# A change to a kernel

A Trainium2 kernel in Tile. Each change is traced through the code before it is run; then its result is given, and at the end why.

## The inputs

From the reference program:

~~~python
kernel_name = 'mk_cond_seq_d1_seqx_r2_beb6f3'
def setup_inputs(seed: int=0):
    np.random.seed(seed)
    _w = jnp.asarray
    def _rec_inputs():
        import jax
        import jax.numpy as jnp
        _rk = jax.random.key(seed)
        x = 1.648e-05 + 1 * jax.random.normal(jax.random.fold_in(_rk, 1), (2, 2048, 576), jnp.float32)
        _lenS = 2048 - jax.random.randint(jax.random.fold_in(_rk, 7), (2,), 0, max(1, 2048 // 4) + 1, jnp.int32)
        _lenS2 = 2048 - jax.random.randint(jax.random.fold_in(_rk, 8), (2,), 0, max(1, 2048 // 4) + 1, jnp.int32)
        cond_1152 = 0.00914911 + 1.00357 * jax.random.normal(jax.random.fold_in(_rk, 11), (2, 576), jnp.float32)
        return (x, cond_1152)
    x, cond_1152 = _rec_inputs()
    def _L0_cond_setup():
        import jax, jax.numpy as jnp
        import numpy as np
        HID = 576
        HEADS = 16
        HD = HID // HEADS
        MLP = int(HID * 4.0)
        def _ln(x, eps, gamma=None, beta=None):
            mu = jnp.mean(x, axis=-1, keepdims=True)
            var = jnp.mean(jnp.square(x - mu), axis=-1, keepdims=True)
            y = (x - mu) / jnp.sqrt(var + eps)
            if gamma is not None:
                y = y * gamma + beta
            return y
        key = jax.random.key(seed)
        ks = jax.random.split(key, 12)
        B, N, C = (8, 512, HID)
        s = lambda k, *sh: jax.random.normal(k, sh, dtype=jnp.float32) * 0.02
        return {'x': jax.random.normal(ks[0], (B, N, C), dtype=jnp.float32), 'c': jax.random.normal(ks[1], (B, C), dtype=jnp.float32), 'w_qkv': s(ks[2], C, 3 * C), 'b_qkv': jnp.zeros((3 * C,), jnp.float32), 'w_proj': s(ks[3], C, C), 'b_proj': jnp.zeros((C,), jnp.float32), 'qn_g': jnp.ones((HD,), jnp.float32), 'qn_b': jnp.zeros((HD,), jnp.float32), 'kn_g': jnp.ones((HD,), jnp.float32), 'kn_b': jnp.zeros((HD,), jnp.float32), 'w1': s(ks[4], C, MLP), 'b1': jnp.zeros((MLP,), jnp.float32), 'w2': s(ks[5], MLP, C), 'b2': jnp.zeros((C,), jnp.float32), 'w_ada': s(ks[6], C, 6 * C), 'b_ada': jnp.zeros((6 * C,), jnp.float32)}
    _L0_cond_all = _L0_cond_setup()
    _L0_cond_in = {k: v for k, v in _L0_cond_all.items() if k in ('w_qkv', 'b_qkv', 'w_proj', 'b_proj', 'qn_g', 'qn_b', 'kn_g', 'kn_b', 'w1', 'b1', 'w2', 'b2', 'w_ada', 'b_ada')}
    del _L0_cond_all
    return {'x': x, 'cond_1152': cond_1152, 'L0_cond_w_qkv': _L0_cond_in['w_qkv'], 'L0_cond_b_qkv': _L0_cond_in['b_qkv'], 'L0_cond_w_proj': _L0_cond_in['w_proj'], 'L0_cond_b_proj': _L0_cond_in['b_proj'], 'L0_cond_qn_g': _L0_cond_in['qn_g'], 'L0_cond_qn_b': _L0_cond_in['qn_b'], 'L0_cond_kn_g': _L0_cond_in['kn_g'], 'L0_cond_kn_b': _L0_cond_in['kn_b'], 'L0_cond_w1': _L0_cond_in['w1'], 'L0_cond_b1': _L0_cond_in['b1'], 'L0_cond_w2': _L0_cond_in['w2'], 'L0_cond_b2': _L0_cond_in['b2'], 'L0_cond_w_ada': _L0_cond_in['w_ada'], 'L0_cond_b_ada': _L0_cond_in['b_ada']}
~~~

## The kernel

This version passes the check below. Parts that the changes do not touch are left out, as marked.

~~~python
from contextlib import ExitStack, contextmanager
import concourse.bass as bass
import concourse.tile as tile
from concourse import mybir
from concourse.masks import make_identity
from concourse._compat import with_exitstack
F32 = mybir.dt.float32
F32R = mybir.dt.float32r
I32 = mybir.dt.int32
AF = mybir.ActivationFunctionType
ALU = mybir.AluOpType
AX = mybir.AxisListType
PSUM = bass.MemoryType.PSUM
P = 128
BOUND = 32.0
FULL = 4
NKC = FULL + 1
DIMS = 32
@with_exitstack
def dit_block(
    ctx: ExitStack,
    tc: tile.TileContext,
    x: bass.AP,
    cond_t: bass.AP,
    w_qkv: bass.AP,
    b_qkv: bass.AP,
    w_proj: bass.AP,
    b_proj: bass.AP,
    qn_g: bass.AP,
    qn_b: bass.AP,
    kn_g: bass.AP,
    kn_b: bass.AP,
    w1: bass.AP,
    b1_t: bass.AP,
    w2: bass.AP,
    b2: bass.AP,
    w_ada: bass.AP,
    b_ada: bass.AP,
    b_ada_t: bass.AP,
    out: bass.AP,
):
    nc = tc.nc
    B, N, C = x.shape
    MLP = w1.shape[1]
    HD = qn_g.shape[0]
    H = C // HD
    NT = N // P
    NPAIR = H // 2
    HALF = C // 2
    BLK = 512
    NBLK = N // BLK
    TPB = BLK // P
    NF = MLP // P
    HV = HD + 1
    NQK = 2 * C // P
    SCALE = HD**-0.5
    const = ctx.enter_context(tc.tile_pool(name="const", bufs=1))
    dram = ctx.enter_context(tc.tile_pool(name="dram", bufs=1, space=bass.MemoryType.DRAM))
    psum = {}
    @contextmanager
    def psum_pools():
        with (
            tc.tile_pool(name="ps_s", bufs=3, space=PSUM) as psum["s"],
            tc.tile_pool(name="ps_a", bufs=1, space=PSUM) as psum["a"],
        ):
            yield
    turns = {}
    def s_tile():
        if "next" in turns:
            turns["next"] = (turns["next"] - 1) % 4
            return psum["s"].tile([P, 2, 512], F32, tag=f"s{turns['next']}", name="s")
        return psum["s"].tile([P, 2, 512], F32, tag="s", name="s")
    def bank():
        return psum["b"].tile([P, 512], F32, tag="b", name="b") if "b" in psum else s_tile()[:, 0, :]
    def acc_tile():
        return psum["a"].tile([P, 512], F32, tag="acc", name="acc")
    def opened(name, bufs=1, side="left"):
        stack = ExitStack()
        pool = stack.enter_context(tc.tile_pool(name=name, bufs=bufs, side=side, reuse_waits="tile"))
        return pool, stack.close
    def opened_psum(**bufs):
        stack = ExitStack()
        for n, count in bufs.items():
            psum[n] = stack.enter_context(
                tc.tile_pool(name=f"ps_{n}", bufs=count, space=PSUM, reuse_waits="tile")
            )
        def close():
            stack.close()
            for n in bufs:
                del psum[n]
        return close
    def load_rows(dst, w):
        nc.sync.dma_start(out=dst[:, 0:4, :], in_=w[0:512, :].rearrange("(k p) f -> p k f", p=P))
        for r0 in (0, 64):
            nc.sync.dma_start(out=dst[r0 : r0 + 64, 4, :], in_=w[512:576, :])
    def halves(ap):
        return ap.rearrange("p (a f) -> p a f", a=2)
    ident = const.tile([P, P], F32, name="ident")
    make_identity(nc, ident)
    eps6 = const.tile([P, 1], F32, name="eps6")
    nc.gpsimd.memset(eps6, 1e-6)
    eps5 = const.tile([P, 1], F32, name="eps5")
    nc.gpsimd.memset(eps5, 1e-5)
    small_sb = const.tile([1, 1], I32, name="small_sb")
    vector_in_order = tc.manual_schedule(engines={mybir.EngineType.DVE})
    vector_in_order.__enter__()
    mod = const.tile([P, 4, NKC, B], F32, name="mod")
    gate_dram = dram.tile([4, B, C], F32, name="gate_dram")
    sil = const.tile([P, NKC, 32], F32, name="sil")
    PART = 320
    def gate_rows(pool, which, b):
        g = pool.tile([P, C], F32, name=f"gate_{which}_{b}")
        nc.sync.dma_start(out=g, in_=gate_dram[which, b, :].partition_broadcast(P))
        return g
    def ada_weights(pool, pair):
        was = [pool.tile([P, NKC, C], F32, name="wa") for _ in pair]
        ws_in = [w_ada[:, j * C : (j + 1) * C] for j in pair]
        for wa, w in zip(was, ws_in):
            nc.sync.dma_start(out=wa[0:64, FULL, :], in_=w[512:576, :])
        for k in (0, 2):
            for wa, w in zip(was, ws_in):
                nc.sync.dma_start(
                    out=wa[:, k : k + 2, :],
                    in_=w[0:512, :].rearrange("(p k) f -> p k f", k=FULL)[:, k : k + 2, :],
                )
        return was
    def ada_rows(was):
        ps = bank()[:, :PART]
        for k in range(NKC):
            kk = P if k < FULL else 64
            for c in range(4):
                i, a = divmod(c, 2)
                nc.tensor.matmul(
                    ps[32 * c : 32 * c + 32, :],
                    sil[:kk, k, :],
                    was[i][:kk, k, 256 * a : 256 * a + PART],
                    start=(k == 0),
                    stop=(k == FULL),
                )
        return ps
    def row_parts(pair):
        for c in range(4):
            i, a = divmod(c, 2)
            n = 256 if a == 0 else PART
            yield i, slice(32 * c, 32 * c + B), slice(256 * a, 256 * a + n), slice(0, n)
    def feature_biases(pool, pair, queue):
        bb = pool.tile([P, PART], F32, name="fb", bufs=1)
        nc.gpsimd.memset(bb, 0.0)
        for i, r, f, n in row_parts(pair):
            b_j = b_ada[pair[i] * C : (pair[i] + 1) * C]
            queue.dma_start(out=bb[r, n], in_=b_j[f].partition_broadcast(B))
        return bb
    def feature_rows(pool, was, bb, ps=None):
        nc.vector.tensor_scalar_add(bb[0:64, :], bb[0:64, :], 1.0)
        ps = ada_rows(was) if ps is None else ps
        rows = pool.tile([P, 384], F32, name="rows", bufs=1)
        nc.vector.tensor_tensor(rows[:, :PART], ps, bb, ALU.add)
        nc.vector.tensor_tensor(rows[:, PART:], ps[:, 256:PART], bb[:, 256:PART], ALU.add)
        return rows
    def features(rows, whichs):
        tp = bank()[:, :384].rearrange("p (s r) -> p s r", s=3)
        for s in range(3):
            nc.tensor.transpose(tp[:, s, :], rows[:, s * P : (s + 1) * P], ident)
        for a, chunks in enumerate((slice(0, 2), slice(2, 5))):
            for i in range(2):
                n = chunks.stop - chunks.start
                r0 = 32 * (2 * i + a)
                nc.vector.tensor_copy(mod[:, whichs[i], chunks, :], tp[:, :n, r0 : r0 + B])
    def gate_biases(pool, pair, bias_ins):
# ... lines 170 to 208 left out
    with psum_pools(), tc.tile_pool(name="ada", bufs=2) as ada:
# ... lines 210 to 240 left out
        turned = s_tile()
# ... lines 242 to 278 left out
    def transposed(src, tail, apart=False):
        ps = s_tile()
        t4, t1 = ps[:, 0, :], (s_tile() if apart else ps)[:, 1, :]
# ... lines 282 to 335 left out
    def attention_inputs(b, qk, vt, vv):
        with tc.tile_pool(name=f"a1_{b}", bufs=1) as a1, tc.tile_pool(name=f"a2_{b}", bufs=3) as a2:
# ... lines 338 to 343 left out
            nc.gpsimd.memset(vt[:, NT * H * HV :], 0.0)
# ... lines 345 to 350 left out
            def products(t, xnt):
                for w in range(3):
                    ps = s_tile()
# ... lines 354 to 394 left out
    def attention(b, qk, vt):
        with tc.tile_pool(name=f"b1_{b}", bufs=1) as b1p, tc.tile_pool(name=f"b2_{b}", bufs=2) as b2p:
# ... lines 397 to 404 left out
            def by_feature(n, p, blk, dst, g):
# ... lines 406 to 410 left out
                tp = s_tile()[:, 0, :]
# ... lines 412 to 426 left out
            def largest(p, step):
# ... lines 428 to 431 left out
                ps = s_tile()
# ... lines 433 to 442 left out
            def shifted_q(p, qb):
                st = stage["m", qb % 2]
                nc.vector.tensor_reduce(
                    st[:, :, :, HD], maxima.pop((p, qb)), AX.X, ALU.max, negate=True
# ... lines 447 to 450 left out
            def scores(p, qt, kc):
                ps = s_tile()
# ... lines 453 to 460 left out
            def values(p, acc, pt, kc):
                for h in range(2):
                    v0 = (kc * H + 2 * p + h) * HV
                    nc.tensor.matmul(
                        acc[64 * h : 64 * h + 64, :],
                        vt[:, v0 : v0 + 64],
# ... lines 467 to 470 left out
            def finish(p, qb, acc):
                ot = b2p.tile([P, BLK], F32, name="ot")
                nc.scalar.copy(ot, acc)
                tp = s_tile()[:, 0, :]
# ... lines 475 to 493 left out
            for p in range(NPAIR):
                behind = None
                for s in range(steps):
# ... lines 497 to 506 left out
                    if kc == 0:
                        acc = acc_tile()
                    behind = (acc, pt, kc)
# ... lines 510 to 513 left out
    def projection(b, qk):
        with tc.tile_pool(name=f"c1_{b}", bufs=1) as c1, tc.tile_pool(name=f"c2_{b}", bufs=3) as c2:
# ... lines 516 to 529 left out
            for t in range(NT):
# ... lines 531 to 534 left out
                ps = s_tile()
# ... lines 536 to 546 left out
    def block_of_any():
        gains_by_partition()
        with tc.tile_pool(name="ada_later", bufs=2) as ada:
# ... lines 550 to 552 left out
        with tc.tile_pool(name="qkv", bufs=1) as qkvp:
            for b in range(B):
                qk = qkvp.tile([P, 2, NT, C], F32, name="qk")
                vt = qkvp.tile([P, NT * H * HV + 64 - HV], F32, name="vt")
                vv = vt[:, 0 : NT * H * HV].rearrange("p (t h e) -> p t h e", t=NT, h=H)
                attention_inputs(b, qk, vt, vv)
                attention(b, qk, vt)
                projection(b, qk)
        with tc.tile_pool(name="m1", bufs=1) as m1, tc.tile_pool(name="m2", bufs=2) as m2:
# ... lines 562 to 589 left out
            for n in range(B * NBLK):
                b, blk = divmod(n, NBLK)
                x1, xnt = nxt
                for f2 in range(NF // 2):
                    ps = s_tile()
# ... lines 595 to 605 left out
                for i in range(TPB):
                    ps = s_tile()
# ... lines 608 to 621 left out
    def head_rows(first, count=HD):
        at = first
        while at < first + count:
            n = min(P - at % P, first + count - at)
            yield at // P, at % P, at - first, n
            at += n
    def block_of_small():
        xs = {}
        def token_tiles(count, width=C, squares=1):
            pool, close = opened("xs", side="right")
            more = [pool.tile([P, width], F32, name=f"xt{i}") for i in range(count - 1)]
# ... lines 633 to 644 left out
        vt = kv.tile([P, NT * H * HV + 64 - HV], F32, name="vt")
        vv = vt[:, 0 : NT * H * HV].rearrange("p (t h e) -> p t h e", t=NT, h=H)
# ... lines 647 to 664 left out
        nc.gpsimd.memset(vt[:, NT * H * HV :], 0.0)
# ... lines 666 to 678 left out
        def rows_chosen(work):
            at = {i: work.tile([P, P], F32, name=f"sel{i}") for i in range(2)}
            for sel in at.values():
                nc.gpsimd.memset(sel, 0.0)
            nc.vector.tensor_copy(
                at[0][0:DIMS, :].rearrange("p (i d) -> p i d", d=DIMS),
                ident[0:DIMS, 0:DIMS].unsqueeze(1).to_broadcast([DIMS, 4, DIMS]),
            )
            for i in range(4):
                nc.vector.tensor_copy(
                    at[1][DIMS : 2 * DIMS, 32 * i : 32 * i + 16].rearrange("p (d r) -> p d r", r=4),
                    ident[DIMS : 2 * DIMS, DIMS:HD].unsqueeze(2).to_broadcast([DIMS, 4, 4]),
                )
            return at
        def gains_by_row(at):
            ps = s_tile()[:, 0, 0:8]
            for i, sel in at.items():
# ... lines 696 to 837 left out
        def tile_loaded(src, queue):
            xt = xs["tiles"].pop(0)
            xs["tiles"].append(xt)
# ... lines 841 to 848 left out
        def squares_turned(xt, queue, squares=None):
# ... lines 850 to 852 left out
            xs["count"] = xs.get("count", 0) + 1
            turned = dram.tile([C, P], F32, name=f"turned{xs['count']}")
# ... lines 855 to 887 left out
        def inputs(b, weights, making, work, xnts, turned, loaded):
# ... lines 889 to 910 left out
            def by_feature(t, w0=0, w1=2, ready=True, queue=nc.sync):
# ... lines 912 to 926 left out
                if t in key_blocks and w1 == 2:
                    taken.append(take_k_block(*key_blocks[t]))
            def product(w, t, ps=None, steps=(0, 1)):
                ps = ps or s_tile()
# ... lines 931 to 957 left out
            def begun(t):
                if t + 4 < NT:
                    loaded[t + 4] = tile_loaded(x[b, (t + 4) * P : (t + 5) * P, :], nc.gpsimd)
                if t + 2 < NT and t + 2 not in xnts:
                    xnts[t + 2] = input_loaded(turned.pop(t + 2), nc.gpsimd)
            def turned_ahead(t):
                if t + 3 in loaded:
                    turned[t + 3] = tile_turned(loaded.pop(t + 3), nc.gpsimd)
# ... lines 966 to 984 left out
            def seven_products(w, t0, operands):
# ... lines 986 to 1005 left out
                for group in ((1,), (2, 6), (5, 7), (4, 3)):
                    ps = s_tile()
# ... lines 1008 to 1050 left out
            def features_begun(t):
                if t < NT and t not in xnts:
                    xnts[t] = input_loaded(turned.pop(t), nc.gpsimd, work if t % 4 == 3 else None)
# ... lines 1054 to 1058 left out
            def finishing(w, t0):
# ... lines 1060 to 1075 left out
                def turned_out():
# ... lines 1077 to 1087 left out
                    if w == 1:
                        if t0 % 4 == 2 and t0 < NT - 2:
                            taken.append(take_k_block(t0 - 2, t0 + 2))
                        elif t0 >= NT - 4:
                            taken.append(take_k_block(t0, t0 + 2))
# ... lines 1093 to 1096 left out
            def rows_made():
                slots["now"] += 1
                if taken and slots["due"][0] <= slots["now"]:
                    slots["due"].pop(0)
                    taken.pop(0)()
# ... lines 1102 to 1185 left out
            if b == 0:
                made, ends_made, bias_made, bias_spread, kept, summed = making
                done, modulated = 3, {0, 1, 2}
                rows = {1: tile_normed(loaded.pop(1))}
                ends_made(2)
                rows[2] = tile_normed(loaded.pop(2))
# ... lines 1192 to 1215 left out
            for t in range(NT - 2):
                modulated_ahead(t)
                begun(t)
                if t >= done:
                    q = product(0, t)
                k = product(1, t) if t >= done else two_steps(1, t)
                if t >= done:
                    biased(0, q, t)
                if b == 0 and t == 0:
                    xnts[done] = input_loaded(turned.pop(done), nc.gpsimd)
                    turned_ahead(t + 1)
                turned_ahead(t)
                biased(1, k, t)
                if t > 0:
                    head_scale(t - 1)
                if t >= done:
                    v = product(2, t)
                    biased(2, v, t)
                if b == 0 and t == TPB + 1:
                    kept()
                if b == 0 and t > TPB + 1 and summed:
                    summed.pop(0)()
                if t >= 2:
                    by_feature(t - 2)
                squared(t)
            t0, t1 = NT - 2, NT - 1
            modulated_ahead(t0)
            k0, k1, q0, q1 = (product(w, t) for w in (1, 0) for t in (t0, t1))
            head_scale(t0 - 1)
            by_feature(t0 - 2, ready=False)
            biased(1, k0, t0)
            squared(t0, 1, 2)
            by_feature(t0 - 1, 1, 2, ready=False)
            head_scale(t0, 1, 2)
            biased(1, k1, t1)
            squared(t1, 1, 2)
            by_feature(t0, 1, 2, ready=False)
            head_scale(t1, 1, 2)
            biased(0, q0, t0)
            squared(t0, 0, 1)
            by_feature(t1, 1, 2, ready=False, queue=nc.gpsimd)
            v0 = product(2, t0)
            key_rows = [*taken]
            for do in key_rows[:-2]:
                do()
            head_scale(t0, 0, 1)
            biased(0, q1, t1)
            squared(t1, 0, 1)
            by_feature(t0 - 1, 0, 1, ready=False)
            v1 = product(2, t1)
            head_scale(t1, 0, 1)
            by_feature(t0, 0, 1, ready=False)
            biased(2, v0, t0)
            by_feature(t1, 0, 1, ready=False)
            biased(2, v1, t1)
            taken = key_rows[-2:]
            return taken
        NG = NT // 4
        def attend(b, pool, hooks, key_rows):
            def scores(p, qb, g):
                i, j = p % 2, qb % 2
                pts = []
                for k0 in (2 * g * P, (2 * g + 1) * P):
                    keys = slice(k0, k0 + P)
                    banks = [bank() for _ in range(4)]
                    for k, q, first in (
                        (km[i], qm[j], True),
                        (ke[i].bitcast(F32R), qe[j].bitcast(F32R), False),
                    ):
                        for r0, ps in zip(range(0, P, 32), banks):
                            r = slice(r0, r0 + (DIMS if first else 4 * (HD - DIMS)))
                            nc.tensor.matmul(ps, k[r, keys], q[r, :], start=first, stop=not first)
                    for c in range(2):
                        pt = pool.tile([P, 2, BLK], F32, name="pt", bufs=5)
                        for h in range(2):
                            nc.scalar.activation(pt[:, h, :], banks[2 * c + h], AF.Exp, scale=SCALE)
                        pts.append((pt, k0 // P + c * NT // 2))
                return pts
            def values(p, pts):
                acc = bank()
                for pt, kc in pts:
# ... lines 1297 to 1304 stand in the diff
                        )
                return acc
            def finish(p, qb, ot, den=None):
                if den is None:
                    den = pool.tile([P, BLK], F32, name="den")
                for h in range(2):
                    sums = den_dram[b, p, qb, h, :]
                    nc.sync.dma_start(out=sums.unsqueeze(0), in_=ot[64 * h + HD : 64 * h + HD + 1, :])
                    nc.sync.dma_start(out=den[64 * h : 64 * h + 64, :], in_=sums.partition_broadcast(64))
                def divided(c0=0, c1=BLK):
                    part = slice(c0, c1)
                    nc.vector.reciprocal(den[:, part], den[:, part])
                    nc.vector.tensor_tensor(ot[:, part], ot[:, part], den[:, part], ALU.mult)
                    cols = slice(qb * BLK + c0, qb * BLK + c1)
                    for h in range(2):
                        for c, row, d, n in head_rows((2 * p + h) * HD):
                            for r in (row,) if c < FULL else (row, row + 64):
                                nc.sync.dma_start(
                                    out=held["qo"][r : r + n, c, cols], in_=ot[64 * h + d : 64 * h + d + n, part]
                                )
                return divided
            steps = [(p, qb, g) for p in range(NPAIR) for qb in range(NBLK) for g in range(NG)]
            behind, later = None, [[] for _ in range(13)]
            ended = None
            for p, qb, g in [*steps, (None, None, None)]:
                pts = None if p is None else scores(p, qb, g)
                if (p, qb) == (0, 0) and g < len(key_rows):
                    key_rows[g]()
                if g == 0 and (p, qb) != (NPAIR - 1, NBLK - 1):
                    for i, do in enumerate(take_q(*((p, qb + 1) if qb + 1 < NBLK else (p + 1, 0)))):
                        later[1 + i].append(do)
                if g == 1 and qb == 0 and p + 1 < NPAIR:
                    for i, do in enumerate(take_k(p + 1)):
                        later[3 + NG * i].append(do)
                if behind is not None:
                    bp, bqb, bg, bpts = behind
                    acc = values(bp, bpts)
                    if bg == 0:
                        last = (bp, bqb) == (NPAIR - 1, NBLK - 1)
                        ot = spare[9][:, :BLK] if last else pool.tile([P, BLK], F32, name="ot", bufs=2)
                        nc.vector.tensor_copy(ot, acc)
                    else:
                        nc.vector.tensor_tensor(ot, acc, ot, ALU.add)
                    if p is None:
                        ended = finish(bp, bqb, ot, spare[10][:, :BLK])
                    elif bg == NG - 1:
                        later[2 if bp == NPAIR - 1 else 3].append(finish(bp, bqb, ot))
                if (p, qb, g) in hooks:
                    due = hooks[p, qb, g]() or []
                    later[1] = due[:1] + later[1]
                    later[2] = due[1:] + later[2]
                later.append([])
                for do in later.pop(0):
                    do()
                behind = (p, qb, g, pts)
            for do in [do for group in later for do in group]:
                do()
            return ended
        def paired_weights(b, less=None):
            pool, close = opened("wp", side="right")
            wp = pool.tile([P, FULL, C], F32, name="wp")
            wp4 = pool.tile([P, 1, HALF], F32, name="wp4")
            less_loaded = lambda: nc.sync.dma_start(out=less, in_=w_proj[512:576, HALF:])
            making = [] if less is None else [less_loaded]
            if less is None:
                less = pool.tile([64, HALF], F32, name="wp4_less")
                less_loaded()
            sums = pool.tile([P, 3, 2, HALF], F32, name="wp_sums")
            nc.sync.dma_start(out=wp, in_=w_proj[0:512, :].rearrange("(k p) f -> p k f", p=P))
            last_chunk(wp4, w_proj, 1, HALF)
            gate_pool, close_gate = opened("gate", side="right")
            gate = gate_rows(gate_pool, 0, b)
            left, right = slice(0, HALF), slice(HALF, C)
            tt = nc.vector.tensor_tensor
            scaled = lambda k0: tt(
                wp[:, k0 : k0 + 2], wp[:, k0 : k0 + 2], gate.unsqueeze(1).to_broadcast([P, 2, C]), ALU.mult
            )
            def ends_scaled():
                tt(wp4[0:64, 0], wp4[0:64, 0], gate[0:64, left], ALU.mult)
                tt(wp4[64:128, 0], wp4[64:128, 0], gate[64:128, right], ALU.mult)
# ... lines 1385 to 1408 left out
        def outputs_in_pairs(b, weights, rooms, scratch, behind):
# ... lines 1410 to 1417 left out
            def seven(t0, more):
# ... lines 1419 to 1430 left out
                for group in ((1,), (2, 6), (5, 7), (4, 3)):
                    ps = s_tile()
# ... lines 1433 to 1453 left out
            def summed(t0, pair):
                for t in (t0, t0 + 1):
                    x1 = x1s.pop(t)
                    nc.vector.tensor_tensor(x1, x1, pair[:, t - t0], ALU.add)
                    nc.gpsimd.dma_start(out=x1_dram[b, t * P : (t + 1) * P, :], in_=x1)
                    wanted.append(t + len(scratch))
# ... lines 1460 to 1464 left out
            for j, t0 in enumerate(range(0, NT, 2)):
# ... lines 1466 to 1470 left out
                while wanted:
                    residual(wanted.pop(0))
# ... lines 1473 to 1482 left out
        def rows_ahead(src, count, places):
# ... lines 1484 to 1489 left out
            def measure(t, at=None):
                at = rows(t) if at is None else at
                st = xs["pool"].tile([P, 2, 6], F32, name="st", bufs=2)
                for a in range(2):
                    nc.vector.bn_stats(st[:, a, :], at[:, a * HALF : (a + 1) * HALF])
                nc.vector.bn_aggr(mv[:, t, :], st.rearrange("p a s -> p (a s)"))
            def root():
                value, half, by = (xs["pool"].tile([P, NT], F32, name=n, bufs=1)[:, :count] for n in ("value", "half", "by"))
                near, tt, ts = rstd[:, :count], nc.vector.tensor_tensor, nc.vector.tensor_scalar
                ts(value, mv[:, :count, 1], 1e-6, None, ALU.add)
# ... lines 1500 to 1528 left out
        for b in range(B):
# ... lines 1530 to 1577 left out
            def also(block, g, do):
                at = (*divmod(block, NBLK), g)
                before = hooks.get(at)
                hooks[at] = (lambda: (before(), do())[0]) if before else do
# ... lines 1582 to 1589 left out
            else:
# ... lines 1591 to 1602 left out
                def features_early():
                    opening["xnts"] = {t: input_loaded(opening["turned"].pop(t), nc.gpsimd) for t in range(3)}
# ... lines 1605 to 1613 left out
            if b + 1 < B:
                for i in range(4):
                    psum["s"].tile([P, 2, 512], F32, tag=f"s{i}", name="s")
                turns["next"] = 3
            wp, close_wp = opening["wp"]
            if b + 1 < B:
# ... lines 1620 to 1624 left out
                behind.setdefault(7, []).append(lambda x1: attention_ended(0, BLK // 2))
                behind.setdefault(9, []).append(lambda x1: attention_ended(BLK // 2))
                behind.setdefault(11, []).append(lambda x1: root())
# ... lines 1628 to 1630 left out
                places = [vt[:, i * size // 2 : (i + 1) * size // 2] for i in range(2)]
                rooms = (
                    [at[:, 0 : 2 * C].rearrange("p (a f) -> p a f", a=2) for at in places],
                    [first_sums] + [sums_room(at[:, 2 * C : 2 * C + 6 * P]) for at in places],
                    [at[:, 2 * C + 6 * P :] for at in places],
# ... lines 1636 to 1638 left out
                nc.gpsimd.memset(vv[:, 0 : -(-size // (H * HV)), :, HD], 1.0)
# ... lines 1640 to 1696 left out
        def due(t, do):
            behind.setdefault(t, []).append(lambda x1: do())
# ... lines 1699 to 1711 left out
        rooms = (
            [at[:, :, 0:C] for at in places[0:2]],
            [first_sums] + [sums_room(at[:, 0, :]) for at in places[2:4]],
# ... lines 1715 to 1733 left out
        banks = stack.enter_context(tc.tile_pool(name="ps_m", bufs=1, space=PSUM, reuse_waits="tile"))
# ... lines 1735 to 1812 left out
        def ahead(job):
            n, f = divmod(job, HF)
            def at(**offsets):
# ... lines 1816 to 1820 left out
            for what, todo in at(read=0, turn=-2, load=-5, modulate=2):
# ... lines 1822 to 1827 left out
                elif what == "read":
                    turned_loaded(block, cols, rows_ahead.pop(todo), nc.sync)
# ... lines 1830 to 1833 left out
        def weights_made(c):
# ... lines 1835 to 1847 left out
            def stored(j, count, src):
                j += 7 * c if not tail else 28
                dst = w_kept[:, :, j * QUARTER : (j + count) * QUARTER].rearrange("i p f -> p i f")
                to_store.append(lambda: nc.sync.dma_start(out=dst, in_=src))
# ... lines 1852 to 1930 left out
        ):
            for job in range(0, NB * HF, 2):
                (n0, f0), (n1, f1) = divmod(job, HF), divmod(job + 1, HF)
                hidden_stored(job - 2)
                while to_store:
                    to_store.pop(0)()
# ... lines 1937 to 1951 left out
                for _ in range(2):
                    if job >= 2 and making_weights:
                        making_weights.pop(0)()
# ... lines 1955 to 1977 left out
        sums[0].append(hs.tile([P, FULL, P], F32, name="fourth"))
# ... lines 1979 to 2072 left out
        for i, (n, m) in enumerate(products):
            if i + 1 < len(products):
                sums_made(i + 1, slice(0, 4))
            while to_finish:
                finished(*to_finish.pop(0))
# ... lines 2078 to 2081 left out
            quadrant, xr = quadrants.get(m), rows_of_x.pop(i, None)
# ... lines 2083 to 2112 left out
            if quadrant:
                to_finish.append((z, n, *quadrant, xr, gate))
# ... lines 2115 to 2125 left out
def kernel(**inputs):
# ... lines 2127 to 2143 left out
    for name, a in laid_out.items():
        a = _np.ascontiguousarray(a)
        arrays[f"in_{name}_dram"] = a
        args.append(nc.dram_tensor(f"in_{name}_dram", a.shape, _mybir.dt.from_np(a.dtype), kind="ExternalInput").ap())
    args.append(nc.dram_tensor("out_0_dram", given["x"].shape, _mybir.dt.float32, kind="ExternalOutput").ap())
# ... lines 2149 to 2152 left out
~~~

## The check

Each version is built for the chip and then run in the instruction-level simulator with its race detector on. The run must end, and the outputs must be finite and agree with the reference within bounds. A version can fail by a data race, a semaphore race, a deadlock, NaN or inf, wrong values, a read of memory that it has not written, or a refusal by the build. The simulator fills memory that was never written with NaN and refuses most reads of bytes that still belong to an earlier tile. Tile gives a tile its slot at its first write; tiles of one tag take their slots in the order in which the code first writes them, while other ready work may be reordered; a deadlock over slots is found when the kernel is built. The race detector takes semaphore waits and drains, with what follows from them, as order. Queue order serves between TensorE's matmuls and transposes, except in the row-tile case below; on another engine it does not order a compute instruction's write after an earlier compute instruction's read, whatever the distance. It also counts as data races, when nothing orders them, two engines on one PSUM bank and 32-partition quadrant, reads included; two matmuls from different row tiles of one tiling mode into one bank and quadrant; and two Pool instructions in which different Q7 cores both read or both write the same 16 partitions, the cores being counted from each operand's start partition. A wait on an engine's compute instruction covers its earlier compute instructions. Most reads of SBUF or PSUM bytes last written under another tensor's name are refused, padding included.

## Change 1, to the kernel above

~~~diff
--- before.py
+++ after.py
@@ -1297,8 +1297,8 @@
                     for h in range(2):
                         v0 = (kc * H + 2 * p + h) * HV
                         nc.tensor.matmul(
-                            acc[64 * h : 64 * h + 64, :],
-                            vt[:, v0 : v0 + 64],
+                            acc[64 * h : 64 * h + HV, :],
+                            vt[:, v0 : v0 + HV],
                             pt[:, h, :],
                             start=pt is pts[0][0],
                             stop=pt is pts[-1][0],
~~~

### Trace

1. One hunk, in `values(p, pts)` of `attend`. The matmul output goes from `acc[64*h : 64*h+64, :]` to `acc[64*h : 64*h+HV, :]`. The stationary operand goes from `vt[:, v0 : v0+64]` to `vt[:, v0 : v0+HV]`. Touched: the PSUM bank from `bank()` (tag "b", or a half of an "s" tile), the SBUF tile `vt`, and downstream `ot` and `den`. No pool, tag or flag changes.

2. Numbers: C = 576; w_qkv and qn_g come from HID = 576, HEADS = 16, so HD = 36, H = 16, HV = 37, NT = 16, NPAIR = 8, NBLK = 4, NG = 4. `vt` has 16·16·37 + 64 − 37 = 9472 + 27 = 9499 columns.

3. Reads of `vt`. First trip p = 0, g = 0: k0 = 0 and 128, c = 0 and 1 give kc = 0, 8, 1, 9. For kc = 0: v0 = 0 and 37, columns 0–36 and 37–73. Middle trip p = 3, kc = 9, h = 1: v0 = (144 + 7)·37 = 5587, columns 5587–5623. Last trip p = 7, kc = 15, h = 1: v0 = 255·37 = 9435, columns 9435–9471, below 9499. Every new range is a subset of the old one, so no new SBUF byte is read; the 27 padding columns set by `memset(vt[:, NT*H*HV:], 0.0)` merely lose a reader.

4. Is the operand legal? The output starts at partition 0 or 64 as before, with 37 partitions, matching 37 stationary columns; K stays 128 and N stays 512, one bank. The Trainium skill, "TensorE: Matmul & The Clock Gate", requires the column position to match the output's start partition at 0/32/64/96; 0 and 64 satisfy that. Lines 1305 onward close the call with no further shape.

5. Accumulation. `start=pt is pts[0][0]` sets the first flag on both h = 0 and h = 1 for the first of four `pt` tiles. The Trainium skill, "PSUM — Partial Sum Buffer", states that the flag clears bits over ⌈M/32⌉·32 partitions from the output's start. With M = 37 that is 64: partitions 0–63 for h = 0, 64–127 for h = 1. The two groups hold disjoint quadrants, and partitions 0–36 and 64–100 sum over four matmuls correctly. The same page warns that data on the inactive partitions of a written quadrant stays untouched: partitions 37–63 and 101–127 of `acc` are written by no matmul of this tile.

6. Who reads `acc`? The step loop: `acc = values(bp, bpts)`, then for bg = 0 `nc.vector.tensor_copy(ot, acc)`, else `nc.vector.tensor_tensor(ot, acc, ot, ALU.add)`. Both take the whole [128, 512] bank. Does any instruction write partitions 37–63 and 101–127 under this tile's name first? `values` is `acc = bank()`, the matmul loop, `return acc`: no memset, no other writer. Before the change the 64-wide matmuls covered 0–63 and 64–127, which is the purpose of the `64 - HV` padding on `vt`. Now 27 + 27 = 54 partitions are read unwritten.

7. What do those bytes hold? First trip (p, qb, g) = (0, 0, 0): `scores` takes 8 banks through `bank()`, each written across all 128 partitions, since `k[r, keys]` has 128 columns. Second trip: 8 more, then `values` takes one from the same tag. PSUM has 8 banks, so the seventeenth allocation reuses a slot. The pool's count stands in lines left out, but no count avoids reuse: earlier phases and these score tiles have written the slot. The 54 partitions therefore still belong to an earlier tile, and the check refuses such a read. The first `tensor_copy(ot, acc)` at bp = 0, bqb = 0, bg = 0 meets this on every schedule.

8. Is `attend` reached? The lines choosing between `block_of_small` and `block_of_any` are left out. Gains are 1, biases 0, and normed heads give scores bounded by 36·SCALE = 6, under `BOUND = 32.0`, which points to the small block running.

9. Remaining places. `finish` reads `ot[64h+36]` for the sums and rows `64h + d` up to `64h + 35` for `qo`; all are written rows, so final values would be right were the read allowed. The stale rows would carry finite scores through the adds and the multiply with `den`. No race: Tile orders the VectorE read after the matmuls on that tile, and both matmuls use one row tile.

10. Weighing: legality, bounds and accumulation close in steps 3 to 5. The whole-bank read of step 6 is certain once `attend` runs, and precedes any NaN or value check. The forecast is a refused read of PSUM partitions 37–63 and 101–127 at the first `tensor_copy(ot, acc)`. The remaining doubt is the unseen branch selection.

Verdict before the run: it reads memory that it has not written, or goes out of bounds (chance of passing: 5 in 100).

### Result

The version read memory that it had not written, or went out of bounds.

~~~text
RuntimeError: Attempt to read data for psum tensor b_1918 (id: 71) accessed memory that's potentially conflicting with
  - b_1870 (line 74, id: 63)
~~~

## Trying a fix

Steps 6 and 7 found it: `b_1918` is likely the `acc` bank, and `b_1870`, eight ids earlier (71 against 63), the slot's last holder. Partitions 37–63 and 101–127 need no reader, in `acc` or `ot`, so the copy, the add and `divided`'s multiply go by head.

~~~diff
--- before.py
+++ after.py
@@ -1315,5 +1315,7 @@
                     part = slice(c0, c1)
                     nc.vector.reciprocal(den[:, part], den[:, part])
-                    nc.vector.tensor_tensor(ot[:, part], ot[:, part], den[:, part], ALU.mult)
+                    for r0 in (0, 64):
+                        made = slice(r0, r0 + HV)
+                        nc.vector.tensor_tensor(ot[made, part], ot[made, part], den[made, part], ALU.mult)
                     cols = slice(qb * BLK + c0, qb * BLK + c1)
                     for h in range(2):
@@ -1343,7 +1345,10 @@
                         last = (bp, bqb) == (NPAIR - 1, NBLK - 1)
                         ot = spare[9][:, :BLK] if last else pool.tile([P, BLK], F32, name="ot", bufs=2)
-                        nc.vector.tensor_copy(ot, acc)
+                        for r0 in (0, 64):
+                            nc.vector.tensor_copy(ot[r0 : r0 + HV, :], acc[r0 : r0 + HV, :])
                     else:
-                        nc.vector.tensor_tensor(ot, acc, ot, ALU.add)
+                        for r0 in (0, 64):
+                            made = slice(r0, r0 + HV)
+                            nc.vector.tensor_tensor(ot[made, :], acc[made, :], ot[made, :], ALU.add)
                     if p is None:
                         ended = finish(bp, bqb, ot, spare[10][:, :BLK])
~~~

Every read of `acc` and `ot` now names only rows 0–36 and 64–100, which the matmuls and then the copy write. `den` is filled in full by its two broadcasts, so `reciprocal` may stay whole. Operands of each vector instruction start at one partition, 0 or 64. No tile or slot is added. The remaining risk is a left-out reader of the whole of `spare[9]`, or a limit met by the additional vector instructions; both look small. Chance of passing: 88 in 100.

The patched version passed the check.

The run confirms that 37-wide matmuls with per-head reads pass; the patched version was not run on a chip. It removes the refused reads: the leftover rows lose their readers. By the printed code, the rows that `finish` stores hold the same values with or without the patch. Nothing of the change is given up, but each of three vector instructions becomes two. The narrowed multiply was not tested alone. The padding fill `nc.gpsimd.memset(vt[:, NT * H * HV :], 0.0)` in `block_of_small` has lost its reader in `values` and could likely go.

## Why change 1 failed

The check's rule decides: most reads of bytes last written under another tensor's name are refused. The 64-wide operand `vt[:, v0 : v0 + 64]` had kept the whole-tile copy and add clean. By the code only the checker objects, since the elementwise leftovers never enter the rows that `finish` stores. The Trainium skill, "PSUM — Partial Sum Buffer", states that unwritten bytes keep old data and stay readable. Chip: not run.

The trace in hindsight. Step 6 decided it: "Now 27 + 27 = 54 partitions are read unwritten", with step 7 placing those bytes under an earlier tile. Step 4's remark on how the matmul call closes is borne out by the printed `)` and `return acc`; step 7's pool count and step 8's choice of `block_of_small` rested on left-out lines. The message settles that the build accepted the 37-wide matmul and that a bank was read over an earlier one's bytes, so a slot was reused. It names no instruction, and so does not confirm that the first trip's copy was the refused read. The pass of the patched version, which keeps the narrow matmuls and narrows their readers, bears step 6 out.

To carry over. When a matmul's output is narrowed to fewer partitions of a freshly allocated PSUM tile, list every reader of that tile, and of the tiles copied from it, and compare its partition range with what is now written under that tile's name.
